# A change to a kernel

A Trainium2 kernel in raw Bass. Each change is traced through the code before it is run; then its result is given, and at the end why.

## The inputs

The reference program's inputs, by name, type and shape:

~~~text
x: float32 [16, 256, 2048]
ctx_1024: float32 [16, 256, 512]
g_xattn: float32 [1]
g_ffn: float32 [1]
L0_xattn_Wq: float32 [256, 256]
L0_xattn_Wk: float32 [256, 256]
L0_xattn_Wv: float32 [256, 256]
L0_xattn_Wskip: float32 [256, 256]
L0_ffn_lora_A: float32 [8, 16, 2048]
L0_ffn_lora_B: float32 [8, 2048, 16]
L0_ffn_W: float32 [2048, 2048]
L0_ffn_bias: float32 [2048]
L0_ffn_lora_weights: float32 [8]
~~~

## The kernel

This version passes the check below. Parts that the changes do not touch are left out, as marked.

~~~python
from contextlib import ExitStack
import concourse.bass as bass
from concourse import mybir
F32 = mybir.dt.float32
F16 = mybir.dt.float16
U32 = mybir.dt.uint32
ALU = mybir.AluOpType
ACT = mybir.ActivationFunctionType
AX = mybir.AxisListType
RMAX = bass.bass_isa.ReduceOp.max
P = 128
EXPONENT = 0x7F800000
TINY = 1e-30
EPS = 1e-5
U_EXP = 10
U2_EXP = 8
P_EXP = 14
IN_EXP = 6
GV_EXP = -7
V_EXP = -3
W_EXP = 12
LORA_SCALE = 2.0
def flamingo_kernel(nc, x, ctx_in, g_xattn, g_ffn, wq, wk, wv, wskip, lora_a, lora_b, w, bias,
                    lora_weights, out):
    B, C, N = x.shape
    M = ctx_in.shape[2]
    NADAPT, RANK, D = lora_a.shape
    O = w.shape[0]
    CT = C // P
    MT = M // P
    CH = 512
    NQ = N // CH
    TPC = CH // P
    TPB = N // P
    KT = D // P
    OC = O // CH
    ST = B * C // P
    XPB = CT * NQ
    assert CT == 2 and MT == 4 and NQ == 4 and TPC == 4 and NADAPT * RANK == P
    x1_dram = nc.dram_tensor("x1_scratch", [B, C, N], F32, kind="Internal").ap()
    x_rows = x.rearrange("b (t p) n -> b p t n", p=P)
    x1_rows = x1_dram.rearrange("b (t p) n -> b p t n", p=P)
    acc_dram = nc.dram_tensor("acc_scratch", [B, C, N], F32, kind="Internal").ap()
# ... lines 44 to 47 left out
    with ExitStack() as outer:
        def sem(name):
            return outer.enter_context(nc.semaphore(name))
        def keep(name, shape, dt):
            return outer.enter_context(nc.sbuf_tensor(name, shape, dt))
# ... lines 53 to 62 left out
        fscale = keep("fscale", [P, 1], F32)
# ... lines 64 to 81 left out
        def load_w_part(eng, n, blk):
            p, h, kk = n // 4, n // 2 % 2, n % 2
            oi, ki = blk // 2, blk % 2
            o0, d0 = 1024 * oi + CH * h, 1024 * p + CH * ki + 256 * kk
            eng.dma_start(w_in[:, n % 2, blk, :, :], w[o0:o0 + CH, d0:d0 + 256].rearrange("(t p) d -> p t d", p=P)
                          ).then_inc(s_wq_in[n % 2], 16)
        def load_w_pair(eng, n):
            for blk in range(4):
                load_w_part(eng, n, blk)
        def load_a_half(eng, p):
            eng.dma_start(a_half[:, :], lora_a.rearrange("n r d -> (n r) d")[:, 1024 * p:1024 * (p + 1)]
                          ).then_inc(s_a_half, 16)
        with ExitStack() as phase:
            def sb(name, shape, dt):
                return phase.enter_context(nc.sbuf_tensor(name, shape, dt))
            def ps(name):
                return phase.enter_context(nc.psum_tensor(name, [P, CH], F32))
# ... lines 99 to 153 left out
            ps_e = [phase.enter_context(nc.psum_tensor(f"ps_e{i}", [P, 2, CH], F32)) for i in range(2)]
# ... lines 155 to 204 left out
            SCANS = O * D // (P * 1024)
            assert SCANS == 2 * B
            w_pieces = w.rearrange("o (h d) -> (o h) d", d=1024).rearrange("(n p) d -> n p d", p=P)
            STEPS = TPB // 2
            NG = STEPS * B
            LAG = 3
            def ahead(g):
                n = g + 3
                return divmod(n, STEPS) if 0 <= n < NG else (None, None)
# ... lines 214 to 216 left out
                    def load_x(b, q):
                        sp.dma_start(xb[:, b % 3, :, q * CH:(q + 1) * CH], x_rows[b, :, :, q * CH:(q + 1) * CH]
                                     ).then_inc(s_x_in[b % 3][q], 16)
                    def load_ctx(b):
                        if b > 0:
                            sp.wait_ge(s_ctxl, b)
                        sp.dma_start(ctxr[:, :, :], ctx_rows[b, :, :, :]).then_inc(s_ctx_in, 16)
# ... lines 224 to 232 left out
                    def store_x1(quarter):
                        b, q = divmod(quarter, NQ)
                        cols = slice(q * CH, (q + 1) * CH)
                        sp.wait_ge(s_x1, CT * quarter + CT)
                        sp.dma_start(x1_rows[b, :, :, cols], xb[:, b % 3, :, cols]).then_inc(s_x1_stored[q], 16)
# ... lines 238 to 246 left out
                    def load_ffn():
                        load_a_half(sp, 0)
                        for n in range(2):
                            load_w_pair(sp, n)
# ... lines 251 to 284 left out
                def _(pool):
                    nc.gpsimd.memset(ident[:, :], 0.0).then_inc(s_ident0, 1)
                    nc.gpsimd.memset(minus_half[:, :], -0.5).then_inc(s_half, 1)
                    pool.wait_ge(s_ident0, 1)
                    nc.gpsimd.affine_select(out=ident[:, :], in_=ident[:, :], compare_op=ALU.not_equal, fill=1.0,
                                            base=0, pattern=[[-1, P]], channel_multiplier=1).then_inc(s_ident, 1)
                    pool.wait_ge(s_half, 1)
                    nc.gpsimd.partition_all_reduce(cmaxa[:, :], minus_half[:, 0:1], P, RMAX).then_inc(s_first, 1)
                    def rstd_of(b):
                        pool.wait_ge(s_vare, b + 1)
                        nc.gpsimd.tensor_tensor(rstd[:, b % 2, :], vare[:, :], minus_half[:, 0:CT],
                                                ALU.pow).then_inc(s_rstd, 1)
                    def u_low(b, i):
                        q, ct = divmod(i, CT)
                        cols = slice(q * CH, (q + 1) * CH)
                        pool.wait_ge(s_uh, 8 * b + i + 1)
                        nc.gpsimd.tensor_tensor(ul[:, ct, cols], u32[:, ct, :], uh[:, ct, cols],
                                                ALU.subtract).then_inc(s_ul, 1)
                    def ctx_max(b):
                        pool.wait_ge(s_cmax, b + 1)
                        if b > 0:
                            nc.gpsimd.tensor_tensor(idle_pool[:, :], minus_half[:, 0:1], minus_half[:, 1:2], ALU.add)
                        nc.gpsimd.partition_all_reduce(cmaxa[:, :], cmax[:, :], P, RMAX).then_inc(s_cmaxa, 1)
                    pool.wait_ge(s_first, 1)
                    ctx_max(0)
                    pool.wait_ge(s_wmax, 3)
                    nc.gpsimd.partition_all_reduce(wmaxa[:, :], wmax[:, :], P, RMAX).then_inc(s_wmaxa, 1)
                    rstd_of(0)
                    for i in range(3):
                        u_low(0, i)
                    for g in range(NG):
                        b, m = divmod(g, STEPS)
                        to, i = ahead(g)
                        if to is not None:
                            u_low(to, i)
                        if m == 0 and b + 1 < B:
                            ctx_max(b + 1)
                        if m == 4 and b + 1 < B:
                            rstd_of(b + 1)
                        if m == 5 and b > 0:
                            pool.wait_ge(s_vare2, b)
                            nc.gpsimd.tensor_tensor(rstd2[:, b - 1, :], vare2[:, :], minus_half[:, 0:CT],
                                                    ALU.pow).then_inc(s_rstd2, 1)
                    pool.wait_ge(s_fmax, 3)
                    nc.gpsimd.partition_all_reduce(fmaxa[:, :], fmax[:, :], P, RMAX).then_inc(s_fmaxa, 1)
                @block.scalar
                def _(act):
                    def ctx_high(b):
                        act.wait_ge(s_csc, 4 * b + 4)
                        nc.scalar.activation(ctxh[:, :, :], ctxr[:, :, :], ACT.Copy,
                                             scale=cscale[:, 0:1]).then_inc(s_ctxh, 1)
# ... lines 336 to 358 left out
                    def load_piece(n):
                        act.dma_start(wscan[:, n % 2, :], w_pieces[n, :, :]).then_inc(s_scan_in[n % 2], 16)
                    def scan(n):
                        if n + 1 < SCANS:
                            if n > 0:
                                act.wait_ge(s_scanned, n)
                            load_piece(n + 1)
                        act.wait_ge(s_scan_in[n % 2], 16 * (n // 2 + 1))
                        nc.scalar.activation(wscan[:, n % 2, :], wscan[:, n % 2, :], ACT.Abs,
                                             accum_out=wabs[:, n:n + 1]).then_inc(s_scanned, 1)
                    def exp_tile(g, t):
                        b, i = g // STEPS, 2 * (g % 2) + t
                        act.wait_ge(s_nbias, 2 * g + t + 1)
                        if t == 0 and g >= 2:
                            act.wait_ge(s_pnl, 2 * (g - 2) + 2)
                        nc.scalar.activation(pf[:, i, :], ps_e[g % 2][:, t, :], ACT.Exp,
                                             bias=nbias[:, i:i + 1], scale=e_scale[:, b % 2:b % 2 + 1],
                                             accum_out=rsum[:, i:i + 1]).then_inc(s_exp, 1)
# ... lines 377 to 416 left out
                    def stats_of(b, i):
                        q, ct = divmod(i, CT)
                        if ct == 0:
                            dve.wait_ge(s_x_in[b % 3][q], 16 * (b // 3 + 1))
                        nc.vector.bn_stats(stats[:, ct, q, :], xb[:, b % 3, ct, q * CH:(q + 1) * CH]
                                           ).then_inc(s_stats, 1)
# ... lines 423 to 431 left out
                    def shift(b):
                        dve.wait_ge(s_rstd, b + 1)
                        nc.vector.scalar_tensor_tensor(out=nmr[:, b % 2, :], in0=mv[:, :, 0], scalar=-1.0,
                                                       in1=rstd[:, b % 2, :], op0=ALU.mult, op1=ALU.mult
                                                       ).then_inc(s_nmr, 1)
                    def ctx_absmax(b):
                        dve.wait_ge(s_ctx_in, 16 * (b + 1))
                        nc.vector.tensor_reduce(cmax[:, :], ctxr[:, :, :], AX.XY, ALU.max,
                                                apply_absolute_value=True).then_inc(s_cmax, 1)
# ... lines 441 to 449 left out
                    def ctx_scale(b):
                        dve.wait_ge(s_cmaxa, b + 1)
                        power_of_two(cpow[:, :], crec[:, :], cscale[:, :], cmaxa[:, :], IN_EXP, s_csc, 4 * b)
# ... lines 453 to 491 left out
                    def row_max(g, t):
                        i = 2 * (g % 2) + t
                        dve.wait_ge(s_energy, 2 * g + t + 1)
                        nc.vector.tensor_reduce(nmax[:, i:i + 1], ps_e[g % 2][:, t, :], AX.X, ALU.max,
                                                negate=True).then_inc(s_nmax, 1)
                    def row_bias(g, t):
                        b, i = g // STEPS, 2 * (g % 2) + t
                        if t == 0 and g % STEPS == 0:
                            dve.wait_ge(s_escale, b + 1)
                        dve.wait_ge(s_nmax, 2 * g + t + 1)
                        nc.vector.tensor_scalar(nbias[:, i:i + 1], nmax[:, i:i + 1], e_scale[:, b % 2:b % 2 + 1], None,
                                                ALU.mult).then_inc(s_nbias, 1)
                    def row_sum(g):
                        i = 2 * (g % 2)
                        dve.wait_ge(s_exp, 2 * g + 2)
                        nc.vector.reciprocal(rrec[:, i:i + 2], rsum[:, i:i + 2]).then_inc(s_rrec, 1)
                    def row_scale(g):
                        i = 2 * (g % 2)
                        dve.wait_ge(s_rrec, g + 1)
                        nc.vector.tensor_scalar(rinv[:, i:i + 2], rrec[:, i:i + 2], 2.0 ** P_EXP, None,
                                                ALU.mult).then_inc(s_rinv, 1)
                    def p_low(g, t):
                        i = 2 * (g % 2) + t
                        dve.wait_ge(s_pnh, 2 * g + t + 1)
                        nc.vector.scalar_tensor_tensor(out=pn[:, i, 1, :], in0=pf[:, i, :],
                                                       scalar=rinv[:, i:i + 1], in1=pn[:, i, 0, :],
                                                       op0=ALU.mult, op1=ALU.subtract).then_inc(s_pnl, 1)
                    def add_piece(n):
                        b, i = divmod(n, STEPS)
                        q, ct = divmod(i, CT)
                        x1 = xb[:, b % 3, ct, q * CH:(q + 1) * CH]
                        dve.wait_ge(s_att, n + 1)
                        nc.vector.scalar_tensor_tensor(out=x1, in0=ps_s[ct][:, :], scalar=a_sum[:, b % 2:b % 2 + 1],
                                                       in1=x1, op0=ALU.mult, op1=ALU.add).then_inc(s_x1, 1)
                    def sum_stats(n):
                        b, i = divmod(n, STEPS)
                        q, ct = divmod(i, CT)
                        dve.wait_ge(s_x1, n + 1)
                        nc.vector.bn_stats(stats2[:, ct, q, :], xb[:, b % 3, ct, q * CH:(q + 1) * CH]
                                           ).then_inc(s_stats2, 1)
# ... lines 532 to 542 left out
                    def bt_quarter(k):
                        dve.wait_ge(s_gv_ps, 4 * B + k + 1)
                        nc.vector.tensor_scalar(
                            bt[:, :].rearrange("q (p t) -> q t p", t=KT)[:, 4 * k:4 * k + 4, :],
                            ps_g[k % 2][:, :].rearrange("q (t p) -> q t p", t=4), coef[:, 0:1], LORA_SCALE,
                            ALU.mult, ALU.mult).then_inc(s_gv, 1)
                    def max_of_lora(i, t):
                        nc.vector.tensor_reduce(fmax[:, i:i + 1], t, AX.X, ALU.max,
                                                apply_absolute_value=True).then_inc(s_fmax, 1)
# ... lines 552 to 666 left out
                    def w_of(i, o):
                        return w_nat[:, i, o * C:(o + 1) * C]
# ... lines 669 to 758 left out
        with ExitStack() as phase:
            def sb(name, shape, dt):
                return phase.enter_context(nc.sbuf_tensor(name, shape, dt))
            NP = 7
            HK = 4
            JOBS = 2 * B
            EV = 2 * NP
            BANK = ("a", "b", "c", "d", "a", "b", "c")
            CHAIN = {0: (0, 0), 2: (0, 1), 4: (1, 1), 6: (1, 0)}
            DIRECT = {1: ((0, 0, 1),), 3: ((1, 1, -1), (0, 1, -1)), 5: ((0, 1, -1),)}
            LO_ORDER = (0, 1, 3, 2, 4, 6, 5)
            SLOT = (0, 1, 2, 3, 0, 1, 2)
            wc = sb("wc", [P, NP, 2, HK, O // 2], F16)
# ... lines 772 to 778 left out
            biasg = bt
            banks = {name: phase.enter_context(nc.psum_tensor(f"ps_{name}", [P, CH], F32))
                     for name in ("a0", "a1", "b0", "b1", "c0", "c1", "d0", "d1")}
            SETS = (("a0", "a1", "b0", "b1"), ("c0", "c1", "d0", "d1"))
            s_unit = sem("s_unit")
            s_sb12 = sem("s_sb12")
            s_whi = sem("s_whi")
            s_tmp = sem("s_tmp")
            s_wlo = sem("s_wlo")
# ... lines 788 to 791 left out
            AREAS = ((0, 0), (1, 1), (0, 1), (1, 0))
# ... lines 793 to 797 left out
            s_prod = sem("s_prod")
            s_ev = sem("s_ev")
            s_run0 = sem("s_run0")
            s_add = sem("s_add")
            s_bias_in = sem("s_bias_in")
            s_biasg = sem("s_biasg")
            s_bias = sem("s_bias")
            def operand(i):
                return {0: u32n[:, 0, 0, :], 1: u32n[:, 0, 1, :], 2: u32n[:, 0, 0, :], 3: st[:, :],
                        4: u32n[:, 1, 0, :], 5: u32n[:, 0, 1, :], 6: u32n[:, 1, 1, :]}[i]
            def region(job, at, h):
                r, oi = at
                return xr[:, job % 2, r, 1024 * oi + CH * h:1024 * oi + CH * (h + 1)]
            def ev_of(job, i, h):
                return EV * job + {1: 1 + h, 2: 3 + h, 3: 6 + 2 * h, 4: 9 + h, 5: 11 + h, 6: 13 + h}[i]
            def add_of(job, i, h):
                return 8 * job + i + h + 1
            with nc.Block() as block:
                @block.sync
                def _(sp):
                    def load_xh(job):
                        p, b = divmod(job, B)
                        if job > 0:
                            sp.wait_ge(s_ulo, NP * job)
                        sp.dma_start(u32n[:, :, :, :].rearrange("p r i c -> p r (i c)"),
                                     x1_rows[b, :, :, 1024 * p:1024 * (p + 1)]).then_inc(s_xh_in, 16)
                    def load_acc(job, at):
                        p, b = divmod(job, B)
                        r, oi = at
                        if job >= 2:
                            sp.wait_ge(s_stored[job % 2][2 * r + oi], 16 * (job // 2))
                        cols = slice(1024 * oi, 1024 * oi + 1024)
                        sp.dma_start(xr[:, job % 2, r, cols], (acc_tiles if p else x1_tiles)[b, r, :, cols]
                                     ).then_inc(s_acc_in[job % 2][2 * r + oi], 16)
                    def store(job, at):
                        p, b = divmod(job, B)
                        r, oi = at
                        if at in ((1, 1), (1, 0)):
                            sp.wait_ge(s_add, add_of(job, 4 if oi else 6, 1))
                        else:
                            sp.wait_ge(s_ev, ev_of(job, 5 if oi else 1, 1))
                        if p and r == oi:
                            sp.wait_ge(s_bias, 4 * b + 3 + r)
                        cols = slice(1024 * oi, 1024 * oi + 1024)
                        sp.dma_start((out_tiles if p else acc_tiles)[b, r, :, cols], xr[:, job % 2, r, cols]
                                     ).then_inc(s_stored[job % 2][2 * r + oi], 16)
                    def turn(job, ops, slots, los, done):
                        sp.wait_ge(s_ulo, NP * job + los)
                        if job >= 2:
                            sp.wait_ge(s_prod, EV * (job - 1))
                        if job in (1, B + 1):
                            sp.wait_ge(s_tlo, 32 * (job // B + 1))
                        sp.dma_start_transpose(
                            out=uc[:, job % 2, ops, :, :, :].rearrange("p o h k n -> p (o h k) n"),
                            in_=un[:, slots, :, :].rearrange("p o h c -> p (o h c)")).then_inc(s_ut[done], 16)
                    def turn_x(job):
                        turn(job, slice(0, 2), slice(0, 2), 2, 0)
                        turn(job, slice(2, 4), slice(2, 4), 4, 1)
                    def turn_y(job):
                        turn(job, slice(6, 7), slice(2, 3), 6, 3)
                        turn(job, slice(4, 6), slice(0, 2), 7, 2)
                    def load_w_again():
                        for at in AREAS:
                            sp.wait_ge(s_stored[1][2 * at[0] + at[1]], 16 * (B // 2))
                            load_w_part(sp, 5, 2 * at[0] + at[1])
                        for n in (6, 7):
# ... lines 864 to 873 left out
                        sp.wait_ge(s_unit, 8 * (n - 1))
                        load_w_pair(sp, n)
                    turn_x(0)
                    turn_y(0)
                    load_xh(1)
                    sp.wait_ge(s_unit, 24)
                    for at in AREAS:
                        load_acc(0, at)
                    sp.wait_ge(s_unit, 32)
                    load_a_half(sp, 1)
                    for job in range(JOBS):
                        if job > 0:
# ... lines 886 to 888 left out
                        if job == B - 1:
                            for at in AREAS:
                                sp.wait_ge(s_stored[0][2 * at[0] + at[1]], 16 * (B // 2))
                            load_w_pair(sp, 4)
                        elif job + 1 < JOBS:
# ... lines 894 to 909 left out
                def _(pool):
                    def t_low(q, n):
                        k, h = q % HK, q // HK % 2
                        i, s = ((3, q % 2), (4, 2), (2, 3), (6, 4))[n]
                        pool.wait_ge(s_whi, NP * q + (3, 4, 6, 7)[n])
                        dst = wc[:, i, :, k, CH * h:CH * (h + 1)]
                        nc.gpsimd.tensor_tensor(dst[:, 1, :], tmp[:, s, :], dst[:, 0, :], ALU.subtract).then_inc(s_tlo, 1)
                    def rstd2_of(job):
                        pool.wait_ge(s_vare2, job + 1)
                        nc.gpsimd.tensor_tensor(rstd2[:, job, :], vare2[:, :], minus_half[:, 0:CT],
                                                ALU.pow).then_inc(s_rstd2, 1)
                    def first_sums(job):
                        pool.wait_ge(s_norm, 2 * job + 2)
                        if job > 0:
                            pool.wait_ge(s_ulo, NP * job)
                        nc.gpsimd.tensor_tensor(st[:, :], u32n[:, 1, 0, :], u32n[:, 1, 1, :], ALU.add).then_inc(s_sum, 1)
                        nc.gpsimd.tensor_tensor(u32n[:, 1, 0, :], u32n[:, 0, 0, :], u32n[:, 1, 0, :], ALU.subtract
                                                ).then_inc(s_sum, 1)
                    def second_sum(job):
                        pool.wait_ge(s_sum, 4 * job + 1)
                        pool.wait_ge(s_ulo, NP * job + 1)
                        nc.gpsimd.tensor_tensor(u32n[:, 0, 0, :], st[:, :], u32n[:, 0, 0, :], ALU.subtract
                                                ).then_inc(s_sum, 1)
                    def last_sum(job):
                        pool.wait_ge(s_sum, 4 * job + 3)
                        pool.wait_ge(s_ulo, NP * job + 2)
                        nc.gpsimd.tensor_tensor(u32n[:, 0, 1, :], u32n[:, 0, 0, :], u32n[:, 0, 1, :], ALU.subtract
                                                ).then_inc(s_sum, 1)
                    def add_run(job, i):
                        r, oi = CHAIN[i]
                        for h in range(2):
                            if i == 0:
                                pool.wait_ge(s_run0, 2 * job + h + 1)
                            else:
                                pool.wait_ge(s_ev, ev_of(job, i, h))
                            if h == 0:
                                pool.wait_ge(s_acc_in[job % 2][2 * r + oi], 16 * (job // 2 + 1))
                            if h == 0 and job >= B and i in (2, 6):
                                pool.wait_ge(s_bias, 4 * (job - B) + {2: 1, 6: 2}[i])
                            o = region(job, CHAIN[i], h)
                            nc.gpsimd.tensor_tensor(o, o, run[:, h, :], ALU.add).then_inc(s_add, 1)
                    def add_bias(job, r, oi):
                        pool.wait_ge(s_acc_in[job % 2][2 * r + oi], 16 * (job // 2 + 1))
                        if (r, oi) == (0, 0):
                            pool.wait_ge(s_ev, ev_of(job, 1, 1))
                        if (r, oi) == (1, 1):
                            pool.wait_ge(s_add, add_of(job, 4, 1))
                        cols = slice(1024 * oi, 1024 * oi + 1024)
                        nc.gpsimd.tensor_tensor(xr[:, job % 2, r, cols], xr[:, job % 2, r, cols], biasg[:, cols],
                                                ALU.add).then_inc(s_bias, 1)
                    for q in range(8):
                        for n in range(4):
                            t_low(q, n)
                        if q == 0:
                            rstd2_of(B - 1)
                        if q == 1:
                            first_sums(0)
                        if q == 2:
                            second_sum(0)
                        if q == 3:
                            last_sum(0)
                    for job in range(B):
                        add_run(job, 0)
                        first_sums(job + 1)
                        second_sum(job + 1)
                        add_run(job, 2)
                        last_sum(job + 1)
                        add_run(job, 4)
                        add_run(job, 6)
                    for q in range(8, 16):
                        for n in range(4):
                            t_low(q, n)
                    pool.wait_ge(s_bias_in, 16)
                    nc.gpsimd.tensor_scalar(biasg[:, :], biasg[:, :], tg[:, 1:2], None, ALU.mult).then_inc(s_biasg, 1)
                    pool.wait_ge(s_biasg, 1)
                    for job in range(B, JOBS):
                        add_run(job, 0)
                        add_bias(job, 0, 1)
                        if job + 1 < JOBS:
# ... lines 989 to 999 left out
                def _(act):
                    def w_copy(q):
                        act.wait_ge(s_unit, 4 * q + 1)
                        if q >= 2:
                            act.wait_ge(s_tmp, 4 * (q - 2) + 2)
                        nc.scalar.activation(tmp[:, 5 + q % 2, :], banks[SETS[q % 2][0]][:, :], ACT.Copy,
                                             scale=fscale[:, 0:1]).then_inc(s_sb12, 1)
                    def b_high(q, i, bank, unit):
                        k, h = q % HK, q // HK % 2
                        act.wait_ge(s_unit, 4 * q + unit)
                        nc.scalar.activation(wc[:, i, 0, k, CH * h:CH * (h + 1)], banks[SETS[q % 2][bank]][:, :],
                                             ACT.Copy, scale=fscale[:, 0:1]).then_inc(s_whi, 1)
                    def t_high(q, n):
                        k, h = q % HK, q // HK % 2
                        i, s = ((3, q % 2), (4, 2), (2, 3), (6, 4))[n]
                        act.wait_ge(s_tmp, 4 * q + n + 1)
                        nc.scalar.activation(wc[:, i, 0, k, CH * h:CH * (h + 1)], tmp[:, s, :], ACT.Copy
                                             ).then_inc(s_whi, 1)
                    def w_quad(q):
                        w_copy(q)
                        b_high(q, 0, 1, 2)
                        b_high(q, 5, 2, 3)
                        t_high(q, 0)
                        t_high(q, 1)
                        b_high(q, 1, 3, 4)
                        t_high(q, 2)
                        t_high(q, 3)
                    def u_high(job, i):
                        if i in (0, 1, 6):
                            act.wait_ge(s_norm, 2 * job + 2)
                        else:
                            act.wait_ge(s_sum, 4 * job + {2: 3, 3: 1, 4: 2, 5: 4}[i])
                        if i in (4, 5):
                            act.wait_ge(s_ut[0], 16 * (job + 1))
                        elif i == 6:
                            act.wait_ge(s_ut[1], 16 * (job + 1))
                        elif job > 0:
                            act.wait_ge(s_ut[{0: 2, 1: 2, 2: 3, 3: 1}[i]], 16 * job)
                        nc.scalar.activation(un[:, SLOT[i], 0, :], operand(i), ACT.Copy).then_inc(s_uhi, 1)
                    def start_run(job, h):
                        act.wait_ge(s_prod, EV * job + h + 1)
                        if job > 0:
                            act.wait_ge(s_add, add_of(job - 1, 6, h))
                        nc.scalar.activation(run[:, h, :], banks["a" + str(h)][:, :], ACT.Copy, scale=a_ffn[:, 0:1]
                                             ).then_inc(s_run0, 1)
                    AT = {2: (0, 1), 3: (3, 2), 5: (4, 6), 6: (5,)}
                    for p in range(2):
                        for q in range(8 * p, 8 * p + 8):
                            w_quad(q)
                            for i in AT.get(q, ()):
                                u_high(0, i)
                        for b in range(B):
                            job = B * p + b
                            for h in range(2):
                                start_run(job, h)
                            if job + 1 < JOBS:
                                for i in LO_ORDER:
                                    u_high(job + 1, i)
                @block.vector
                def _(dve):
                    def t_make(q, n):
                        bank = {0: 1, 1: 2, 2: 2, 3: 3}[n]
                        s = (q % 2, 2, 3, 4)[n]
                        sub = {0: tmp[:, 5 + q % 2, :], 1: tmp[:, 5 + q % 2, :], 2: tmp[:, q % 2, :],
                               3: tmp[:, 3, :]}[n]
                        dve.wait_ge(s_whi, NP * q + (1, 2, 2, 5)[n])
                        if n == 0:
                            dve.wait_ge(s_sb12, q + 1)
                            if q >= 2:
                                dve.wait_ge(s_tlo, 4 * (q - 2) + 1)
                        elif q >= 1:
                            dve.wait_ge(s_tlo, 4 * (q - 1) + n + 1)
                        if n == 2:
                            dve.wait_ge(s_tmp, 4 * q + 1)
                        if n == 3:
                            dve.wait_ge(s_tmp, 4 * q + 3)
                        nc.vector.scalar_tensor_tensor(
                            out=tmp[:, s, :], in0=banks[SETS[q % 2][bank]][:, :], scalar=fscale[:, 0:1], in1=sub,
                            op0=ALU.mult, op1=ALU.add if n == 2 else ALU.subtract).then_inc(s_tmp, 1)
                    def b_low(q, i, bank, his):
                        k, h = q % HK, q // HK % 2
                        dve.wait_ge(s_whi, NP * q + his)
                        dst = wc[:, i, :, k, CH * h:CH * (h + 1)]
                        nc.vector.scalar_tensor_tensor(
                            out=dst[:, 1, :], in0=banks[SETS[q % 2][bank]][:, :], scalar=fscale[:, 0:1],
                            in1=dst[:, 0, :], op0=ALU.mult, op1=ALU.subtract).then_inc(s_wlo, 1)
                    def w_quad(q):
                        t_make(q, 0)
                        b_low(q, 0, 1, 1)
                        t_make(q, 1)
                        t_make(q, 2)
                        b_low(q, 5, 2, 2)
                        t_make(q, 3)
                        b_low(q, 1, 3, 5)
# ... lines 1094 to 1103 left out
                    def normalise(job):
                        b = job % B
                        dve.wait_ge(s_xh_in, 16 * (job + 1))
                        dve.wait_ge(s_rstd2, b + 1)
                        for r in range(CT):
                            rows = u32n[:, r, :, :].rearrange("p i c -> p (i c)")
                            nc.vector.tensor_scalar(rows, rows, mv2[:, b, r, 0:1], rstd2[:, b, r:r + 1],
                                                    ALU.subtract, ALU.mult).then_inc(s_norm, 1)
                    def u_low(job, i):
                        dve.wait_ge(s_uhi, NP * job + LO_ORDER.index(i) + 1)
                        nc.vector.tensor_tensor(un[:, SLOT[i], 1, :], operand(i), un[:, SLOT[i], 0, :],
                                                ALU.subtract).then_inc(s_ulo, 1)
                    def evict(job, k):
                        i, h = divmod(k, 2)
                        if i == 0:
                            return
                        dve.wait_ge(s_prod, EV * job + k + 1)
                        bank = banks[BANK[i] + str(h)][:, :]
                        if i in CHAIN:
                            dve.wait_ge(s_add, add_of(job, i - 2, h))
                            nc.vector.scalar_tensor_tensor(out=run[:, h, :], in0=bank, scalar=a_ffn[:, 0:1],
                                                           in1=run[:, h, :], op0=ALU.mult, op1=ALU.add
                                                           ).then_inc(s_ev, 1)
                            return
                        for r, oi, sign in DIRECT[i]:
                            if i == 1:
                                dve.wait_ge(s_add, add_of(job, 0, h))
                            elif r == 1:
                                dve.wait_ge(s_acc_in[job % 2][3], 16 * (job // 2 + 1))
                            elif i == 3:
                                dve.wait_ge(s_add, add_of(job, 2, h))
                            else:
                                dve.wait_ge(s_ev, ev_of(job, 3, h))
                            o = region(job, (r, oi), h)
                            nc.vector.scalar_tensor_tensor(
                                out=o, in0=bank, scalar=(a_ffn if sign > 0 else na_ffn)[:, 0:1],
                                in1=o, op0=ALU.mult, op1=ALU.add).then_inc(s_ev, 1)
                    def prepare(job, k):
                        steps = (3, 4, 5, 7, 8)
                        if k == steps[0]:
                            normalise(job)
                        for s, ops in zip(steps[1:], ((0, 1), (3, 2), (4, 6), (5,))):
                            if k == s:
                                for i in ops:
                                    u_low(job, i)
                    AT = {2: (0, 1), 3: (3, 2), 5: (4, 6), 6: (5,)}
                    for p in range(2):
# ... lines 1151 to 1155 left out
                                normalise(0)
                            for i in AT.get(q, ()):
                                u_low(0, i)
                        for b in range(B):
                            job = B * p + b
                            for k in range(EV):
                                evict(job, k)
                                if job + 1 < JOBS:
                                    prepare(job + 1, k)
                @block.tensor
                def _(pe):
                    def unit(q, n):
                        oi, ki = ((1, 0), (0, 0), (1, 1), (0, 1))[n]
                        p, h, k = q // 8, q // HK % 2, q % HK
                        bank = banks[SETS[q % 2][n]]
                        for t in range(4):
                            nc.tensor.matmul(bank[:, t * P:(t + 1) * P],
                                             w_in[:, q // 2 % 2, 2 * oi + ki, t, (k % 2) * P:(k % 2 + 1) * P],
                                             ident[:, :], is_transpose=True, start=t == 0, stop=False)
                        o0 = 1024 * oi + CH * h
                        nc.tensor.matmul(bank[:, :], a_half[:, CH * ki + P * k:CH * ki + P * (k + 1)],
                                         bt[:, o0:o0 + CH], start=False, stop=True).then_inc(s_unit, 1)
                    def product(job, i, h):
                        p = job // B
                        if h == 0 and i in (0, 2, 4, 6):
                            pe.wait_ge(s_ut[i // 2], 16 * (job + 1))
                        if job % B == 0:
                            q = 8 * p + HK * h + HK - 1
                            pe.wait_ge(s_wlo, max(3 * (8 * p + (7 if BANK[i] in "ab" else 8)),
                                                  3 * q + {0: 1, 5: 2, 1: 3}.get(i, 0)))
                            if i not in (0, 1, 5):
                                pe.wait_ge(s_tlo, 4 * q + {3: 1, 4: 2, 2: 3, 6: 4}[i])
                        if i == 4:
                            pe.wait_ge(s_run0, 2 * job + h + 1)
                        elif i >= 5:
                            pe.wait_ge(s_ev, ev_of(job, i - 4, h))
                        elif job > 0:
                            pe.wait_ge(s_ev, ev_of(job - 1, (4, 5, 6, 3)[i], h))
                        bank = banks[BANK[i] + str(h)]
                        for k in range(HK):
                            hi, lo = uc[:, job % 2, i, 0, k, :], uc[:, job % 2, i, 1, k, :]
                            wh, wl = (wc[:, i, s, k, CH * h:CH * (h + 1)] for s in range(2))
                            nc.tensor.matmul(bank[:, :], hi, wh, start=k == 0, stop=False)
                            nc.tensor.matmul(bank[:, :], hi, wl, start=False, stop=False)
                            ins = nc.tensor.matmul(bank[:, :], lo, wh, start=False, stop=k == HK - 1)
                        ins.then_inc(s_prod, 1)
                    for p in range(2):
                        pe.wait_ge(s_a_half, 16 * (p + 1))
                        for q in range(8 * p, 8 * p + 8):
                            if q % 2 == 0:
                                pe.wait_ge(s_wq_in[q // 2 % 2], 64 * (q // 4 + 1))
                            if q >= 2:
                                pe.wait_ge(s_wlo, 3 * (q - 1))
                            if q in (8, 9):
                                pe.wait_ge(s_ev, ev_of(B - 1, q - 3, 1))
                            for n in range(4):
                                unit(q, n)
                        for b in range(B):
                            for k in range(EV):
                                product(B * p + b, k // 2, k % 2)
_INS = ["x", "ctx_1024", "g_xattn", "g_ffn", "L0_xattn_Wq", "L0_xattn_Wk", "L0_xattn_Wv", "L0_xattn_Wskip",
        "L0_ffn_lora_A", "L0_ffn_lora_B", "L0_ffn_W", "L0_ffn_bias", "L0_ffn_lora_weights"]
def kernel(**inputs):
    import numpy as _np
    import concourse.bacc as _bacc
    from concourse import mybir as _mybir
    from concourse.bass_utils import run_bass_kernel_spmd as _run
    nc = _bacc.Bacc("TRN2", target_bir_lowering=False, num_devices=1)
    arrays, args = {}, []
    for name in _INS:
        a = _np.ascontiguousarray(inputs[name])
        arrays[f"in_{name}"] = a
        args.append(nc.dram_tensor(f"in_{name}", a.shape, _mybir.dt.from_np(a.dtype), kind="ExternalInput").ap())
    args.append(nc.dram_tensor("out_0", inputs["x"].shape, _mybir.dt.float32, kind="ExternalOutput").ap())
    flamingo_kernel(nc, *args)
    r = _run(nc, [arrays], core_ids=[0])
    return r.results[0]["out_0"]
~~~

## The check

Each version is built for the chip and then run in the instruction-level simulator with its race detector on. The run must end, and the outputs must be finite and agree with the reference within bounds. A version can fail by a data race, a semaphore race, a deadlock, NaN or inf, wrong values, a read of memory that it has not written, or a refusal by the build. The simulator fills memory that was never written with NaN and refuses most reads of bytes that still belong to an earlier tile.

## Change 1, to the kernel above

~~~diff
--- before.py
+++ after.py
@@ -779,7 +779,12 @@
             biasg = bt
             banks = {name: phase.enter_context(nc.psum_tensor(f"ps_{name}", [P, CH], F32))
                      for name in ("a0", "a1", "b0", "b1", "c0", "c1", "d0", "d1")}
-            SETS = (("a0", "a1", "b0", "b1"), ("c0", "c1", "d0", "d1"))
+            def bank_of(q, n):
+                return banks["abcd"[n] + ("0" if q % 8 in (1, 3) else "1")]
+            def order(job):
+                if job % B == 0:
+                    return [(i, h) for h in range(2) for i in range(NP)]
+                return [(i, h) for i in range(NP) for h in range(2)]
             s_unit = sem("s_unit")
             s_sb12 = sem("s_sb12")
             s_whi = sem("s_whi")
@@ -809,8 +814,14 @@
                 r, oi = at
                 return xr[:, job % 2, r, 1024 * oi + CH * h:1024 * oi + CH * (h + 1)]
             def ev_of(job, i, h):
+                if job % B == 0:
+                    return EV * job + NP * h + {1: 1, 2: 2, 3: 4, 4: 5, 5: 6, 6: 7}[i]
                 return EV * job + {1: 1 + h, 2: 3 + h, 3: 6 + 2 * h, 4: 9 + h, 5: 11 + h, 6: 13 + h}[i]
+            def prod_of(job, i, h):
+                return EV * job + order(job).index((i, h)) + 1
             def add_of(job, i, h):
+                if job % B == 0:
+                    return 8 * job + 4 * h + i // 2 + 1
                 return 8 * job + i + h + 1
             with nc.Block() as block:
                 @block.sync
@@ -836,7 +847,9 @@
                             sp.wait_ge(s_add, add_of(job, 4 if oi else 6, 1))
                         else:
                             sp.wait_ge(s_ev, ev_of(job, 5 if oi else 1, 1))
-                        if p and r == oi:
+                        if job == B:
+                            sp.wait_ge(s_bias, 4)
+                        elif p and r == oi:
                             sp.wait_ge(s_bias, 4 * b + 3 + r)
                         cols = slice(1024 * oi, 1024 * oi + 1024)
                         sp.dma_start((out_tiles if p else acc_tiles)[b, r, :, cols], xr[:, job % 2, r, cols]
@@ -874,11 +887,11 @@
                         sp.wait_ge(s_unit, 8 * (n - 1))
                         load_w_pair(sp, n)
                     turn_x(0)
-                    turn_y(0)
-                    load_xh(1)
                     sp.wait_ge(s_unit, 24)
                     for at in AREAS:
                         load_acc(0, at)
+                    turn_y(0)
+                    load_xh(1)
                     sp.wait_ge(s_unit, 32)
                     load_a_half(sp, 1)
                     for job in range(JOBS):
@@ -935,21 +948,24 @@
                         pool.wait_ge(s_ulo, NP * job + 2)
                         nc.gpsimd.tensor_tensor(u32n[:, 0, 1, :], u32n[:, 0, 0, :], u32n[:, 0, 1, :], ALU.subtract
                                                 ).then_inc(s_sum, 1)
-                    def add_run(job, i):
+                    def add_run(job, i, hs=(0, 1)):
                         r, oi = CHAIN[i]
-                        for h in range(2):
+                        for h in hs:
                             if i == 0:
                                 pool.wait_ge(s_run0, 2 * job + h + 1)
                             else:
                                 pool.wait_ge(s_ev, ev_of(job, i, h))
                             if h == 0:
                                 pool.wait_ge(s_acc_in[job % 2][2 * r + oi], 16 * (job // 2 + 1))
-                            if h == 0 and job >= B and i in (2, 6):
+                            if h == 0 and job > B and i in (2, 6):
                                 pool.wait_ge(s_bias, 4 * (job - B) + {2: 1, 6: 2}[i])
                             o = region(job, CHAIN[i], h)
                             nc.gpsimd.tensor_tensor(o, o, run[:, h, :], ALU.add).then_inc(s_add, 1)
                     def add_bias(job, r, oi):
                         pool.wait_ge(s_acc_in[job % 2][2 * r + oi], 16 * (job // 2 + 1))
+                        if job == B:
+                            pool.wait_ge(s_ev, ev_of(job, 6, 1))
+                            pool.wait_ge(s_add, add_of(job, 6, 1))
                         if (r, oi) == (0, 0):
                             pool.wait_ge(s_ev, ev_of(job, 1, 1))
                         if (r, oi) == (1, 1):
@@ -957,18 +973,31 @@
                         cols = slice(1024 * oi, 1024 * oi + 1024)
                         nc.gpsimd.tensor_tensor(xr[:, job % 2, r, cols], xr[:, job % 2, r, cols], biasg[:, cols],
                                                 ALU.add).then_inc(s_bias, 1)
-                    for q in range(8):
-                        for n in range(4):
-                            t_low(q, n)
-                        if q == 0:
-                            rstd2_of(B - 1)
-                        if q == 1:
-                            first_sums(0)
-                        if q == 2:
-                            second_sum(0)
-                        if q == 3:
-                            last_sum(0)
-                    for job in range(B):
+                    def first_job(p):
+                        job = B * p
+                        for q in range(8 * p, 8 * p + 8):
+                            for n in range(4):
+                                t_low(q, n)
+                            if q == 0:
+                                rstd2_of(B - 1)
+                            if q == 1:
+                                first_sums(0)
+                            if q == 2:
+                                second_sum(0)
+                            if q == 3:
+                                last_sum(0)
+                            if q % 8 in (5, 6, 7):
+                                add_run(job, 2 * (q % 8 - 5), (0,))
+                        add_run(job, 6, (0,))
+                        add_run(job, 0, (1,))
+                        first_sums(job + 1)
+                        second_sum(job + 1)
+                        add_run(job, 2, (1,))
+                        last_sum(job + 1)
+                        add_run(job, 4, (1,))
+                        add_run(job, 6, (1,))
+                    first_job(0)
+                    for job in range(1, B):
                         add_run(job, 0)
                         first_sums(job + 1)
                         second_sum(job + 1)
@@ -976,13 +1005,13 @@
                         last_sum(job + 1)
                         add_run(job, 4)
                         add_run(job, 6)
-                    for q in range(8, 16):
-                        for n in range(4):
-                            t_low(q, n)
+                    first_job(1)
                     pool.wait_ge(s_bias_in, 16)
                     nc.gpsimd.tensor_scalar(biasg[:, :], biasg[:, :], tg[:, 1:2], None, ALU.mult).then_inc(s_biasg, 1)
                     pool.wait_ge(s_biasg, 1)
-                    for job in range(B, JOBS):
+                    for at in ((0, 1), (1, 0), (0, 0), (1, 1)):
+                        add_bias(B, *at)
+                    for job in range(B + 1, JOBS):
                         add_run(job, 0)
                         add_bias(job, 0, 1)
                         if job + 1 < JOBS:
@@ -1002,12 +1031,12 @@
                         act.wait_ge(s_unit, 4 * q + 1)
                         if q >= 2:
                             act.wait_ge(s_tmp, 4 * (q - 2) + 2)
-                        nc.scalar.activation(tmp[:, 5 + q % 2, :], banks[SETS[q % 2][0]][:, :], ACT.Copy,
+                        nc.scalar.activation(tmp[:, 5 + q % 2, :], bank_of(q, 0)[:, :], ACT.Copy,
                                              scale=fscale[:, 0:1]).then_inc(s_sb12, 1)
                     def b_high(q, i, bank, unit):
                         k, h = q % HK, q // HK % 2
                         act.wait_ge(s_unit, 4 * q + unit)
-                        nc.scalar.activation(wc[:, i, 0, k, CH * h:CH * (h + 1)], banks[SETS[q % 2][bank]][:, :],
+                        nc.scalar.activation(wc[:, i, 0, k, CH * h:CH * (h + 1)], bank_of(q, bank)[:, :],
                                              ACT.Copy, scale=fscale[:, 0:1]).then_inc(s_whi, 1)
                     def t_high(q, n):
                         k, h = q % HK, q // HK % 2
@@ -1037,7 +1066,7 @@
                             act.wait_ge(s_ut[{0: 2, 1: 2, 2: 3, 3: 1}[i]], 16 * job)
                         nc.scalar.activation(un[:, SLOT[i], 0, :], operand(i), ACT.Copy).then_inc(s_uhi, 1)
                     def start_run(job, h):
-                        act.wait_ge(s_prod, EV * job + h + 1)
+                        act.wait_ge(s_prod, prod_of(job, 0, h))
                         if job > 0:
                             act.wait_ge(s_add, add_of(job - 1, 6, h))
                         nc.scalar.activation(run[:, h, :], banks["a" + str(h)][:, :], ACT.Copy, scale=a_ffn[:, 0:1]
@@ -1048,10 +1077,13 @@
                             w_quad(q)
                             for i in AT.get(q, ()):
                                 u_high(0, i)
+                            if q % 8 == 4:
+                                start_run(B * p, 0)
                         for b in range(B):
                             job = B * p + b
                             for h in range(2):
-                                start_run(job, h)
+                                if b > 0 or h == 1:
+                                    start_run(job, h)
                             if job + 1 < JOBS:
                                 for i in LO_ORDER:
                                     u_high(job + 1, i)
@@ -1074,14 +1106,14 @@
                         if n == 3:
                             dve.wait_ge(s_tmp, 4 * q + 3)
                         nc.vector.scalar_tensor_tensor(
-                            out=tmp[:, s, :], in0=banks[SETS[q % 2][bank]][:, :], scalar=fscale[:, 0:1], in1=sub,
+                            out=tmp[:, s, :], in0=bank_of(q, bank)[:, :], scalar=fscale[:, 0:1], in1=sub,
                             op0=ALU.mult, op1=ALU.add if n == 2 else ALU.subtract).then_inc(s_tmp, 1)
                     def b_low(q, i, bank, his):
                         k, h = q % HK, q // HK % 2
                         dve.wait_ge(s_whi, NP * q + his)
                         dst = wc[:, i, :, k, CH * h:CH * (h + 1)]
                         nc.vector.scalar_tensor_tensor(
-                            out=dst[:, 1, :], in0=banks[SETS[q % 2][bank]][:, :], scalar=fscale[:, 0:1],
+                            out=dst[:, 1, :], in0=bank_of(q, bank)[:, :], scalar=fscale[:, 0:1],
                             in1=dst[:, 0, :], op0=ALU.mult, op1=ALU.subtract).then_inc(s_wlo, 1)
                     def w_quad(q):
                         t_make(q, 0)
@@ -1113,11 +1145,10 @@
                         dve.wait_ge(s_uhi, NP * job + LO_ORDER.index(i) + 1)
                         nc.vector.tensor_tensor(un[:, SLOT[i], 1, :], operand(i), un[:, SLOT[i], 0, :],
                                                 ALU.subtract).then_inc(s_ulo, 1)
-                    def evict(job, k):
-                        i, h = divmod(k, 2)
+                    def evict(job, i, h):
                         if i == 0:
                             return
-                        dve.wait_ge(s_prod, EV * job + k + 1)
+                        dve.wait_ge(s_prod, prod_of(job, i, h))
                         bank = banks[BANK[i] + str(h)][:, :]
                         if i in CHAIN:
                             dve.wait_ge(s_add, add_of(job, i - 2, h))
@@ -1156,18 +1187,24 @@
                                 normalise(0)
                             for i in AT.get(q, ()):
                                 u_low(0, i)
+                            for i in {5: (1,), 6: (2, 3), 7: (4, 5)}.get(q % 8, ()):
+                                evict(B * p, i, 0)
                         for b in range(B):
                             job = B * p + b
-                            for k in range(EV):
-                                evict(job, k)
-                                if job + 1 < JOBS:
-                                    prepare(job + 1, k)
+                            for k, (i, h) in enumerate(order(job)):
+                                if b > 0 or k >= NP - 1:
+                                    evict(job, i, h)
+                                if b > 0:
+                                    if job + 1 < JOBS:
+                                        prepare(job + 1, k)
+                                elif k >= NP - 1:
+                                    prepare(job + 1, k - 4)
                 @block.tensor
                 def _(pe):
                     def unit(q, n):
                         oi, ki = ((1, 0), (0, 0), (1, 1), (0, 1))[n]
                         p, h, k = q // 8, q // HK % 2, q % HK
-                        bank = banks[SETS[q % 2][n]]
+                        bank = bank_of(q, n)
                         for t in range(4):
                             nc.tensor.matmul(bank[:, t * P:(t + 1) * P],
                                              w_in[:, q // 2 % 2, 2 * oi + ki, t, (k % 2) * P:(k % 2 + 1) * P],
@@ -1181,8 +1218,7 @@
                             pe.wait_ge(s_ut[i // 2], 16 * (job + 1))
                         if job % B == 0:
                             q = 8 * p + HK * h + HK - 1
-                            pe.wait_ge(s_wlo, max(3 * (8 * p + (7 if BANK[i] in "ab" else 8)),
-                                                  3 * q + {0: 1, 5: 2, 1: 3}.get(i, 0)))
+                            pe.wait_ge(s_wlo, 3 * (q + 1))
                             if i not in (0, 1, 5):
                                 pe.wait_ge(s_tlo, 4 * q + {3: 1, 4: 2, 2: 3, 6: 4}[i])
                         if i == 4:
@@ -1204,15 +1240,18 @@
                         for q in range(8 * p, 8 * p + 8):
                             if q % 2 == 0:
                                 pe.wait_ge(s_wq_in[q // 2 % 2], 64 * (q // 4 + 1))
-                            if q >= 2:
-                                pe.wait_ge(s_wlo, 3 * (q - 1))
-                            if q in (8, 9):
-                                pe.wait_ge(s_ev, ev_of(B - 1, q - 3, 1))
+                            if q % 8 >= 2:
+                                pe.wait_ge(s_wlo, 3 * (8 * p + (0, 0, 1, 2, 3, 5, 6, 7)[q % 8]))
                             for n in range(4):
+                                if q == 8:
+                                    pe.wait_ge(s_ev, ev_of(B - 1, (4, 5, 6, 6)[n], 1))
                                 unit(q, n)
+                            for i in {4: (0, 1), 5: (2, 3), 6: (4, 5), 7: (6,)}.get(q % 8, ()):
+                                product(B * p, i, 0)
                         for b in range(B):
-                            for k in range(EV):
-                                product(B * p + b, k // 2, k % 2)
+                            for i, h in order(B * p + b):
+                                if b > 0 or h == 1:
+                                    product(B * p + b, i, h)
 _INS = ["x", "ctx_1024", "g_xattn", "g_ffn", "L0_xattn_Wq", "L0_xattn_Wk", "L0_xattn_Wv", "L0_xattn_Wskip",
         "L0_ffn_lora_A", "L0_ffn_lora_B", "L0_ffn_W", "L0_ffn_bias", "L0_ffn_lora_weights"]
 def kernel(**inputs):
~~~

### Trace

1. Hunks in order.
 - `SETS` becomes `bank_of(q, n)`: letter by n, half 0 for q%8 in (1,3), else half 1. `order(job)` is added: h-major for jobs 0 and B.
 - `ev_of` and `add_of` get h-major forms for those jobs; `prod_of` is new.
 - `store`: job B waits `s_bias` 4.
 - Sync prologue: `load_acc(0)` moves ahead of `turn_y(0)` and `load_xh(1)`.
 - GpSimd: `add_run` takes `hs`, `first_job(p)` interleaves adds with `t_low`, and job B's bias comes last.
 - ScalarE: `start_run(B*p, 0)` after quad 4.
 - VectorE: h=0 evictions after quads 5 to 7; the rest and `prepare(job+1, k-4)` in the job loop.
 - PE: new `s_wlo` waits, h=0 products after units 4 to 7, `s_ev` waits at q=8.

2. Banks under the units. Halves for q=0..7 are 1,0,1,0,1,1,1,1. Prior users: q=2 after 0, q=3 after 1, q=4 after 2, then each after its predecessor. The table `(0,0,1,2,3,5,6,7)` gives `s_wlo` 3, 6, 9, 15, 18, 21, which are the ends of q=0,1,2,4,5,6. Does the third `s_wlo` of a quad cover every bank reader? The last is `b_low(q,1,3,5)`, which waits for the fifth `s_whi`, behind `w_copy` and all three `b_high` on ScalarE; the VectorE readers precede it. ScalarE and VectorE queues are strict FIFO by the Trainium skill's TensorE page, and the semaphore fires on completion. Closed.

3. Units at q=8 meet job B-1's half 1 products. Per letter the waits are `ev_of(B-1, (4,5,6,6)[n], 1)`: the last user of a1 is i=4, b1 i=5, c1 i=6, d1 i=3 (earlier than 6). q=9 uses half 0, whose last eviction is `ev_of(B-1,6,0)` = EV*job+13, below the 14 already awaited at n=3. Closed.

4. Products against units. Job 0, h=0 waits `s_wlo` 3*(3+1)=12, so q=3, the last unit in half 0, is drained. h=1 waits 24, so q=7 is drained. For p=1 the values are 36 and 48. The weights read are wc's h=0 columns from q=0..3 while q=4..7 write the h=1 columns; the `s_tlo` waits 4q+n remain. In p=1, q=8 rewrites h=0 only after units that PE issued behind all earlier products, and the skill says matmuls complete in program order. Closed.

5. Counters. `evict` increments per half: i=1,2 once, 3 twice, 4,5,6 once, giving 1,2,4,5,6,7 and +7 for h=1; `ev_of` says the same. `add_of` for h=0: 1,2,3,4; h=1: 5..8; `first_job` issues i=0,2,4 at q=5,6,7, then (6,0), then h=1. `prod_of`: PE issues (0,0),(1,0) after q=4, then 2,3, then 4,5, then 6, then h=1; indices 1..14 agree. Job 1's `start_run` awaits `add_of(0,6,0)`=4 and `add_of(0,6,1)`=8, the last GpSimd reads of each run half.

6. Does p=0 close into a cycle? ScalarE after quad 4 runs `start_run(0,0)`, needing product 1, issued after units 4; `s_ut[0]` needs `s_ulo` 2, from VectorE's quad 2. GpSimd at q=5 finishes `t_low(5)` and waits `s_run0` 1 and `s_acc_in[0][0]` 16. Sync now issues that load after `s_unit` 24, reached by units 5. VectorE's `evict(0,1,0)` at q=5 waits product 2 and `s_add` 1: met. With the old order the load would sit behind `turn_y(0)`, needing `s_ulo` 7 from VectorE's quad 6, a cycle; the move removes it.

7. Quad 6: units 6 need `s_wlo` 18, done before the evictions. Product 4 needs `s_ut[2]`, from `u_low(0,5)` after VectorE's quad 6, ahead of `evict` 2 and 3. Product 5 needs `s_ev` 1, met. `evict(0,3,0)` needs `s_add` 2: GpSimd after `t_low(6)` needs only `s_ev` 2. Quad 7: `evict(0,4,0)` needs product 5; product 6 needs `s_ev` 2 and `s_ut[3]`. The post-loop `add_run(0,6,(0,))` needs `s_ev` 7, from k=6 of VectorE's job loop. No cycle.

8. The h=1 tail of job 0. k=7 normalises job 1, k=8 evicts (1,1) on `s_add` 5, then lows 0,1; k=9 evicts (2,1), then lows 3,2, needing `s_sum` 5 and 7; GpSimd issues `first_sums(1)` and `second_sum(1)` before `add_run(0,2,(1,))`, with `s_ulo` 8 met at k=8. `prepare` steps 7 and 8 fall at k=11 and 12. The last index is k=13, so no step is dropped.

9. Shared memory regions. (0,1): `add_run` 2, then `evict` 3 on `s_add` 2, then `evict` 5 on `s_ev` 4. (1,1): `evict` 3, then `add_run` 4 on `s_ev` 5. (0,0): `add_run` 0, then `evict` 1; `store` waits event 8. For h=1 GpSimd skips `s_acc_in`, but the h=0 call on the same queue already awaited it. Every store threshold is an h=1 value above its h=0 counterpart.

10. Bias of job B. `add_bias(B)` waits `ev_of(B,6,1)` and `add_of(B,6,1)`, so every other writer is done. Four increments bring `s_bias` to 4, and job B+1's first test, 4*1+1, still lines up. Bias waits inside `add_run` are excluded by `job > B`. Ordered.

11. Does p=1 cycle? GpSimd at q=13 needs `s_acc_in` 144 for job B before VectorE can proceed to quad 14, and PE after units 14 needs `s_ut[2]` of job B. Also, job B's stores now wait until all of its products are evicted, while VectorE's k=11 needs `turn_x(B+1)`. Where Sync issues those loads, turns and stores lies in the left-out part of `load_w_again` and of the job loop, which cannot be settled here. The printed dependencies of `load_acc(B)` are earlier stores, and those of `turn_y(B)` are lows finished during job B-1 and products through job B-2; neither itself needs a later quad.

12. Other buffers: `run` is now written from quad 4 instead of after all quads. Its declaration is in lines 772 to 778, left out, so an overlap with a unit-phase buffer cannot be checked. Printed writers and readers of `run` are ordered by `s_run0`, `s_add` and `s_ev`.

13. Weighing. No printed line yields a race, a wrong count or a cycle. The riskiest new access is product (0,i,0) into half 0 banks between units, closed by `pe.wait_ge(s_wlo, 3 * (q + 1))`. The remaining risk is a hang in the second pass from Sync's unprinted order. The forecast is a pass.

Verdict before the run: it passes the check (chance of passing: 66 in 100).

### Result

The version passed the check. It also gave the right result on a Trainium2 chip.

## Why change 1 passed

A near version deadlocked:

~~~text
DeadlockException: Deadlock detected!
simulate(): machine quiescent with 16 timeline(s) still parked — deadlock:
  Core 0: DVE waits for PL, PL waits for SP, SP waits for DVE.
  Core 0: DVE is stuck at I-15517 (TensorScala
~~~

From that version to this one:

~~~diff
--- before.py
+++ after.py
@@ -888,9 +888,9 @@
                         load_w_pair(sp, n)
                     turn_x(0)
-                    turn_y(0)
-                    load_xh(1)
                     sp.wait_ge(s_unit, 24)
                     for at in AREAS:
                         load_acc(0, at)
+                    turn_y(0)
+                    load_xh(1)
                     sp.wait_ge(s_unit, 32)
                     load_a_half(sp, 1)
~~~

The easiest place to break was the first pass. VectorE now runs `evict(B * p, i, 0)` after quad 5, ahead of quad 6. `evict(0, 1, 0)` waits `s_add` 1, which comes from GpSimd's `add_run(0, 0, (0,))`. That add waits `s_acc_in[0][0]` 16, so Sync must issue `load_acc(0, (0, 0))` without needing VectorE's quad 6. It does: the load follows `sp.wait_ge(s_unit, 24)`, and units 0 to 5 give 6 × 4 = 24.

In the near version `turn_y(0)` and `load_xh(1)` stood before the load. The first transpose of `turn_y(0)` waits `s_ulo` 6, which VectorE reaches before `evict(0, 1, 0)`. The second waits `s_ulo` 7, which is `u_low(0, 5)` after quad 6, behind that evict. `load_xh(1)` also waits 7. This is the message's ring: DVE waits for PL (`s_add`), PL for SP (`s_acc_in`), SP for DVE (`s_ulo`). I-15517 is likely that evict's `scalar_tensor_tensor`; the name is cut off.

The kernel before the change had the same Sync order, but its first evict came after all quads of the pass. The rule comes from the code, with in-order queues: a wait must not stand ahead of work that its own increment depends on.

The trace in hindsight. Step 6 decided it: it closed the ring with the moved `load_acc(0)` and named the cycle of the old order, `s_ulo` 7 from quad 6, which fits the ring of engines in the near version's message. One statement is false, in step 7: "GpSimd after `t_low(6)` needs only `s_ev` 2". `add_run(0, 2, (0,))` has h == 0 and `CHAIN[2]` is (0, 1), so it also waits `s_acc_in[0][1]` 16; the same `AREAS` loop issues that load, so the conclusion stands. Step 11 left the second pass's Sync order open and step 12 the storage of `run`; both rested on left-out lines. The passing run settles the hang in the simulator and shows no fault from the storage of `run`; the chip's result was also right.

To carry over. When evictions are moved between earlier stages of a pass, follow each new wait through the other engines to the DMA queue, and check that no wait ahead of the needed load on that queue depends on work behind the moved eviction.
